# A change to a kernel

A Trainium2 kernel in raw Bass. Each change is traced through the code before it is run; then its result is given, and at the end why.

## The inputs

From the reference program:

~~~python
kernel_name = 'mk_adaln_d1_jaxref_r8_b87bcb'
_drawn_inputs = setup_inputs
def setup_inputs(seed: int=0):
    np.random.seed(seed)
    _w = jnp.asarray
    def _L0_attn_setup():
        import jax, jax.numpy as jnp
        import numpy as np
        NHEAD = 8
        ATTN_EPS = 1e-06
        LN_EPS = 1e-05
        def _layernorm(y, g, b):
            mu = jnp.mean(y, axis=-1, keepdims=True)
            var = jnp.var(y, axis=-1, keepdims=True)
            return (y - mu) * jax.lax.rsqrt(var + LN_EPS) * g + b
        key = jax.random.key(seed)
        ks = jax.random.split(key, 6)
        B, L, D = (2, 1024, 128)
        s = 1.0 / np.sqrt(D)
        return {'x': jax.random.normal(ks[0], (B, L, D), jnp.float32), 'Wq': jax.random.normal(ks[1], (D, D), jnp.float32) * s, 'Wm': jax.random.normal(ks[2], (D, D), jnp.float32) * s, 'W1': jax.random.normal(ks[3], (D, 2 * D), jnp.float32) * s, 'W2': jax.random.normal(ks[4], (2 * D, D), jnp.float32) * (1.0 / np.sqrt(2 * D)), 'g1': jnp.ones((D,), jnp.float32), 'b1': jnp.zeros((D,), jnp.float32), 'g2': jnp.ones((D,), jnp.float32), 'b2': jnp.zeros((D,), jnp.float32)}
    _L0_attn_in = _L0_attn_setup()
    def _L0_ffn_setup():
        import jax, jax.numpy as jnp
        import numpy as np
        key = jax.random.key(seed)
        k0, k1, k2, k3 = jax.random.split(key, 4)
        B, S, D, F, E = (8, 256, 128, 256, 8)
        x = jax.random.normal(k0, (B, S, D), dtype=jnp.float32)
        Wg = jax.random.normal(k1, (D, E), dtype=jnp.float32) * 0.02
        W1 = jax.random.normal(k2, (E, D, F), dtype=jnp.float32) * 0.02
        W2 = jax.random.normal(k3, (E, F, D), dtype=jnp.float32) * 0.02
        return {'x': x, 'Wg': Wg, 'W1': W1, 'W2': W2}
    _L0_ffn_in = _L0_ffn_setup()
    _L0_c = _w((lambda *s: np.random.randn(*s).astype(np.float32) * 0.05)(2, 128))
    _L0_wmod = _w((lambda *s: np.random.randn(*s).astype(np.float32) * 0.05)(128, 6 * 128) * 128 ** (-0.5))
    _d = {'L0_attn_x': _L0_attn_in['x'], 'L0_attn_Wq': _L0_attn_in['Wq'], 'L0_attn_Wm': _L0_attn_in['Wm'], 'L0_attn_W1': _L0_attn_in['W1'], 'L0_attn_W2': _L0_attn_in['W2'], 'L0_attn_g1': _L0_attn_in['g1'], 'L0_attn_b1': _L0_attn_in['b1'], 'L0_attn_g2': _L0_attn_in['g2'], 'L0_attn_b2': _L0_attn_in['b2'], 'L0_ffn_Wg': _L0_ffn_in['Wg'], 'L0_ffn_W1': _L0_ffn_in['W1'], 'L0_ffn_W2': _L0_ffn_in['W2'], 'L0_c': _L0_c, 'L0_wmod': _L0_wmod}
    _x0 = _d['L0_attn_x']
    _d['L0_attn_x'] = jax.random.normal(jax.random.fold_in(jax.random.key(seed), 1), (2, 2048, 128), dtype=_x0.dtype)
    del _x0
    return _d
def setup_inputs(seed=0):
    import zlib
    import numpy as np
    out = dict(_drawn_inputs(seed))
    spreads = {'L0_attn_g1': (1.0, 0.2),
     'L0_attn_b1': (0.0, 0.334),
     'L0_attn_g2': (1.0, 0.2),
     'L0_attn_b2': (0.0, 0.332)}
    factors = {'L0_ffn_Wg': 8.0, 'L0_ffn_W1': 8.0, 'L0_ffn_W2': 8.0}
    for name, (base, spread) in spreads.items():
        noise = np.random.default_rng([zlib.crc32(name.encode()), seed]).standard_normal(out[name].shape)
        drawn = base * np.exp(spread * noise) if base else spread * noise
        out[name] = jnp.asarray(drawn.astype(out[name].dtype))
    for name, factor in factors.items():
        out[name] = (out[name] * factor).astype(out[name].dtype)
    return out
~~~

## The kernel

This version passes the check below. Parts that the changes do not touch are left out, as marked.

~~~python
from contextlib import ExitStack
import concourse.bass as bass
from concourse import mybir
F32 = mybir.dt.float32
BF16 = mybir.dt.bfloat16
I32 = mybir.dt.int32
ALU = mybir.AluOpType
ACT = mybir.ActivationFunctionType
AX = mybir.AxisListType
P = 128
B, L, D = 2, 2048, 128
H, HD = 8, 16
E, F = 8, 256
CAP = B * L // E
TB = L // P
NT = B * TB
GT = 4
# ... lines 18 to 22 left out
BITS = 3
HALF = 15
ROUNDS = HALF // BITS
NC = 2 ** BITS
DV = 5
EARLY = 4
NI = NT + E - 1
R = 16
RO = 12
# ... lines 32 to 39 stand in the diff
            return ctx.enter_context(nc.psum_tensor(name, [P, 512], F32))
        def sem(name):
            return ctx.enter_context(nc.semaphore(name))
        x_sb = sb("x_sb", [P, NT, D])
# ... lines 44 to 48 left out
        wg = sb("wg", [P, E]); wmod_sb = sb("wmod_sb", [P, 6 * D]); cT = sb("cT", [P, B])
        rows = sb("rows", [P, 4, D])
        wmT = sb("wmT", [P, D])
        wmx = sb("wmx", [P, D + F])
# ... lines 53 to 63 stand in the diff
        gaR = sb("gaR", [P, B, D]); gbR = sb("gbR", [P, B, D]); sgn = sb("sgn", [P, B, D]); modr = sb("modr", [P, B, 5 * D])
        rA = sb("rA", [P, B, D]); rB = sb("rB", [P, B, D]); rC = sb("rC", [P, B, D]); rD = sb("rD", [P, B, D])
        cbR = sb("cbR", [P, B, D]); dgb = sb("dgb", [P, D])
# ... lines 67 to 70 left out
        gts = sb("gts", [P, B, P]); kvt = sb("kvt", [P, B, P]); mall = sb("mall", [P, B, D + F])
        z = sb("z", [P, 2, GT * H]); qp = sb("qp", [P, 2, W]); qT = sb("qT", [P, 2, W])
        hid = sb("hid", [P, 2, 2, W]); ssq = sb("ssq", [P, 2, 2 * GT]); yv = sb("yv", [P, 2, 2 * GT]); yr = sb("yr", [P, 2, 2 * GT])
# ... lines 74 to 87 stand in the diff
        inv = sb("inv", [P, 3, NI]); idf = sb("idf", [P, NT])
        gidx = sb("gidx", [P, NT], I32)
        flag = sb("flag", [P, NT]); wslot = sb("wslot", [P, NI])
        expf = sb("expf", [P, B, TB]); item = sb("item", [P, NT])
        endi = sb("endi", [P, E], I32); enext = sb("enext", [P, E]); eplus = sb("eplus", [P, E])
        eidf = sb("eidf", [P, NI]); eid = sb("eid", [P, NI], I32)
        tilf = sb("tilf", [P, NI]); tsl = sb("tsl", [P, NI], I32)
# ... lines 95 to 97 left out
        def take(name, width):
            at = used[name]
            used[name] = at + width
            return spaces[name][:, at:at + width]
# ... lines 102 to 113 left out
        junk = hT[:, :, :].rearrange("p a c -> p (a c)").bitcast(BF16).rearrange("p (n c) -> p n c", c=B * P)
# ... lines 115 to 117 left out
        pT, pF, pQ0, pQ1, pH0, pH1, pG, pL = (psum(n) for n in ("pT", "pF", "pQ0", "pQ1", "pH0", "pH1", "pG", "pL"))
        pQ, pH, pGL = (pQ0, pQ1), (pH0, pH1), (pG, pL)
        names = """ld_c ld_mod ld_attn ld_moe consts
            silu_exp silu_done mod_cols cols_ready mod_rows rows_read wmT_ready wmT_done wmw1_ready wmx_done qb_ready prep_done rows_done
            stats1 rs1 xn1 tx hT_done q_ready neg_done exp_done feat_done tf ft_done gt_done acc_done
# ... lines 123 to 129 stand in the diff
        S = {n: sem(n) for n in names}
        ld_x = [sem(f"ld_x{g}") for g in range(G)]
        gathered = [sem(f"gathered{k}") for k in range(R)]
        scattered = [sem(f"scattered{k}") for k in range(RO)]
        block = ctx.enter_context(nc.Block())
        def bgroup(t, g):
            return t[:, g * GT:(g + 1) * GT, :]
        def row4(r):
            return r.unsqueeze(1).to_broadcast([P, GT, D])
# ... lines 139 to 163 left out
        def _(gp):
            n = 0
            def link(ins):
                nonlocal n
                n += 1
                ins.then_inc(S["pool"], 1)
                gp.wait_ge(S["pool"], n)
            gp.memset(ident[:, :], 0.0)
            gp.memset(ones[:, :], 1.0)
            gp.memset(onesb[:, :], 1.0)
            gp.memset(same16[:, :], 1.0)
# ... lines 175 to 184 stand in the diff
            gp.affine_select(out=ident[:, :], in_=ident[:, :], compare_op=ALU.not_equal, fill=1.0, base=0,
# ... lines 186 to 191 stand in the diff
            gp.iota(eplus[:, :], pattern=[[1, E]], base=1, channel_multiplier=0, allow_small_or_imprecise_dtypes=True)
            gp.iota(iota[:, :], pattern=[[1, P]], base=0, channel_multiplier=0, allow_small_or_imprecise_dtypes=True)
            gp.iota(iotaj[:, :], pattern=[[1, NI]], base=0, channel_multiplier=0, allow_small_or_imprecise_dtypes=True)
            for b in range(B):
                gp.iota(val[:, 0, b * TB:(b + 1) * TB], pattern=[[0, TB]], base=b * L, channel_multiplier=TB,
# ... lines 197 to 209 stand in the diff
            def rs_a(g):
                gp.wait_ge(S["stats1"], g + 1)
                rsqrt(rs[:, g, :], mv[:, g, :, 1], ve[:, g, :], 1.0, LN_EPS, GT).then_inc(S["rs1"], 1)
# ... lines 213 to 225 left out
            def qprime(g):
# ... lines 227 to 230 left out
                gp.tensor_tensor(qp[:, g % 2, :].rearrange("p (t c) -> p t c", c=HD),
                                 bgroup(feat, g).rearrange("p t (h c) -> p (t h) c", c=HD),
                                 z[:, g % 2, :].unsqueeze(2).to_broadcast([P, GT * H, HD]), ALU.mult).then_inc(S["qp_done"], 1)
# ... lines 234 to 257 left out
            gp.wait_ge(S["keys"], 1)
# ... lines 259 to 262 left out
            for q in range(POOLQ, 4):
                for t in range(q * nq, (q + 1) * nq):
                    last = gp.tensor_scalar(ohlo[:, t, :], iota[:, :], lo[:, t:t + 1], None, ALU.is_equal)
                last.then_inc(S["lo_ready"], 1)
            gp.wait_ge(S["slots_done"], 1)
            gp.wait_ge(S["tab_done"], 16 * 2 * G)
            def gather(t):
                gp.indirect_dma_start(row[:, t % R, :], None, table[:, :], bass.IndirectOffsetOnAxis(gidx[:, t:t + 1], 0),
                                      bounds_check=B * L - 1, oob_is_err=False).then_inc(gathered[t % R], 16)
# ... lines 272 to 283 left out
        def _(act):
# ... lines 285 to 290 left out
            act.activation(ec[:, :], cT[:, :], ACT.Exp, scale=-1.0).then_inc(S["silu_exp"], 1)
            act.wait_ge(S["cols_ready"], 1)
            def a_hT(g):
# ... lines 294 to 297 left out
                act.activation(hT[:, g % 2, :], pT[:, :], ACT.Identity, bias=colm[:, 0, b:b + 1],
                               scale=colm[:, 1, b:b + 1]).then_inc(S["hT_done"], 1)
            def a_exp(g):
# ... lines 301 to 303 left out
                act.activation(ex[:, g % 2, :], pQ[g % 2][:, :], ACT.Relu, scale=-1.0).then_inc(S["neg_done"], 1)
                act.wait_ge(S["neg_done"], g + 1)
                act.activation(ex[:, g % 2, :], ex[:, g % 2, :], ACT.Exp, scale=-1.0).then_inc(S["exp_done"], 1)
            def a_ft(g):
                act.wait_ge(S["tf"], g + 1)
                act.copy(bgroup(feat, g), pF[:, :].rearrange("p (t d) -> p t d", d=D)).then_inc(S["ft_done"], 1)
            def a_gts(b):
                act.wait_ge(S["gt_done"], GB * (b + 1))
                act.copy(gts[:, b, :], pGL[b][:, 0:P]).then_inc(S["gts_done"], 1)
            def a_mall(b):
                act.wait_ge(S["mall_ready"], b + 1)
                act.copy(mall[:, b, :], pH1[:, 0:D + F]).then_inc(S["mall_done"], 1)
            for s in range(G + 3):
                if s < G:
                    a_hT(s)
                if s == 0:
                    act.wait_ge(S["mod_rows"], 1)
                    lv = pL[:, :].rearrange("p (b n) -> p b n", b=B)
                    for b in range(B):
                        act.copy(modr[:, b, 0:4 * D], pH[b][:, :])
                    act.activation(cbR[:, :, :], lv[:, :, 0:D], ACT.Identity, bias=ones[:, 0:1])
                    act.copy(modr[:, :, 4 * D:5 * D], lv[:, :, D:2 * D]).then_inc(S["rows_read"], 1)
# ... lines 326 to 333 left out
            def a_qT(g):
# ... lines 335 to 337 left out
                act.copy(qT[:, g % 2, :], pF[:, :]).then_inc(S["qT_done"], 1)
# ... lines 339 to 343 left out
            def a_square(g, k, ready, done):
# ... lines 345 to 347 left out
                for t in range(GT):
                    last = act.activation(sqj[:, g % 2, k * GT + t, :], pQ[k][:, t * D:(t + 1) * D], ACT.Square,
                                          accum_out=ssq[:, g % 2, k * GT + t:k * GT + t + 1])
                last.then_inc(S[done], 1)
            def a_h2(g):
# ... lines 353 to 356 left out
                act.activation(h2T[:, g % 2, :], pT[:, :], ACT.Identity, bias=colm[:, 2, b:b + 1],
                               scale=colm[:, 3, b:b + 1]).then_inc(S["h2_done"], 1)
# ... lines 359 to 370 left out
            act.wait_ge(S["lmax"], 1)
            act.activation(pe_[:, :, :, :].rearrange("p b e t -> p (b e t)"), m1[:, :, :, :].rearrange("p b e t -> p (b e t)"),
                           ACT.Exp).then_inc(S["exp2"], 1)
            for n in range(2 * ROUNDS):
                k = n // ROUNDS
                act.wait_ge(S["keys"], k + 1)
                if n:
                    act.wait_ge(S["digits"], 2 * n)
                keys = (khi, klo)[k]
                for j in range(DV, NC):
# ... lines 381 to 386 stand in the diff
            def a_w(i):
                e = act.value_load(eid[0:1, i:i + 1], min_val=0, max_val=E - 1)
                act.copy(wcur[:, i % RW:i % RW + 1, :], ew[:, bass.ds(e, 1), 0:F]).then_inc(S["w_done"], 1)
# ... lines 390 to 407 left out
        def _(te):
            te.wait_ge(S["consts"], 1)
            te.wait_ge(S["silu_done"], 1)
            te.wait_ge(S["ld_mod"], 16)
            for n, j in enumerate((0, 1, 3, 4)):
                mm = te.matmul(pG[:, 2 * n:2 * n + 2], wmod_sb[:, j * D:(j + 1) * D], siluT[:, :], start=True, stop=True)
            mm.then_inc(S["mod_cols"], 1)
            te.wait_ge(S["silu_done"], 2)
            def p_tx(g):
# ... lines 417 to 419 left out
                for t in range(GT):
                    mm = te.transpose(pT[:, t * P:(t + 1) * P], xn[:, g, t, :], ident[:, :])
                mm.then_inc(S["tx"], 1)
# ... lines 423 to 427 left out
            def p_tf(g):
# ... lines 429 to 431 left out
                for t in range(GT):
                    mm = te.transpose(pF[:, t * P:(t + 1) * P], featT[:, (g * GT + t) * P:(g * GT + t + 1) * P], ident[:, :])
                mm.then_inc(S["tf"], 1)
            def p_gt(g):
                b = g // GB
                te.wait_ge(S["ft_done"], g + 1)
                for t in range(GT):
                    mm = te.matmul(pGL[b][:, 0:P], xn[:, g, t, :], feat[:, g * GT + t, :],
                                   start=(g % GB == 0 and t == 0), stop=(g % GB == GB - 1 and t == GT - 1))
                mm.then_inc(S["gt_done"], 1)
# ... lines 442 to 451 left out
            for s in range(G + 3):
                if s < G:
                    p_tx(s)
                if s == 0:
# ... lines 456 to 459 left out
                    mm.then_inc(S["mod_rows"], 1)
# ... lines 461 to 470 left out
                if s == 5:
                    te.wait_ge(S["rows_read"], 1)
                    te.transpose(pH0[:, 0:P], wm[:, :], ident[:, :]).then_inc(S["wmT_ready"], 1)
                    for b in range(B):
                        mm = te.matmul(pH1[:, b * P:(b + 1) * P], saB[:, b, :], wq[:, :], start=True, stop=True)
                    mm.then_inc(S["qb_ready"], 1)
# ... lines 477 to 483 left out
            def p_den(g):
# ... lines 485 to 490 left out
                mm.then_inc(S["den_ready"], 1)
            def p_tq(g):
# ... lines 493 to 495 left out
                for t in range(GT):
                    mm = te.transpose(pF[:, t * P:(t + 1) * P], qp[:, g % 2, t * P:(t + 1) * P], ident[:, :])
                mm.then_inc(S["tq"], 1)
            def p_y1(g):
# ... lines 500 to 505 left out
                for t in range(GT):
                    mm = te.matmul(pQ0[:, t * D:(t + 1) * D], qT[:, g % 2, t * P:(t + 1) * P], mall[:, b, 0:D],
                                   start=True, stop=True)
                mm.then_inc(S["y1_ready"], 1)
# ... lines 510 to 514 left out
                for f in range(2):
                    mm = te.matmul(pH[f][:, :], mall[:, b, D + f * P:D + (f + 1) * P], qT[:, g % 2, :], start=True, stop=True)
                mm.then_inc(S["m1_ready"], 1)
            def p_y2(g):
# ... lines 519 to 522 left out
                for t in range(GT):
                    for f in range(2):
                        mm = te.matmul(pQ1[:, t * D:(t + 1) * D], hid[:, g % 2, f, t * P:(t + 1) * P], w2[:, f, :],
                                       start=(f == 0), stop=(f == 1))
                mm.then_inc(S["y2_ready"], 1)
            def p_tx3(g):
# ... lines 529 to 531 left out
                for t in range(GT):
                    mm = te.transpose(pT[:, t * P:(t + 1) * P], xn[:, g, t, :], ident[:, :])
                mm.then_inc(S["tx3"], 1)
            def p_lg(g):
                te.wait_ge(S["h2_done"], g + 1)
                for t in range(GT):
                    k = g * GT + t
                    mm = te.matmul(pL[:, k * E:(k + 1) * E], h2T[:, g % 2, t * P:(t + 1) * P], wg[:, :], start=True, stop=True)
                mm.then_inc(S["lg_ready"], 1)
# ... lines 541 to 555 left out
            te.wait_ge(S["probs"], 1)
            for b in range(B):
                mm = te.transpose(pT[:, b * P:(b + 1) * P], pr[:, b, :, :].rearrange("p e t -> p (e t)"), ident[:, :])
            mm.then_inc(S["prt_ready"], 1)
# ... lines 560 to 589 stand in the diff
                if q >= POOLQ:
                    te.wait_ge(S["lo_ready"], q - POOLQ + 1)
                mm = te.matmul(pG[:, 0:2 * NT], ohlo[:, t, :], ohi[:, t, :, :].rearrange("p v j -> p (v j)"),
                               start=(t == 0), stop=(t == NT - 1))
            mm.then_inc(S["inv_ready"], 1)
            def p_xt(t):
                te.wait_ge(gathered[t % R], 16 * (t // R + 1))
                te.transpose((pT, pF)[t % 2][:, 0:P], row[:, t % R, 0:D], ident[:, :]).then_inc(S["xt_ready"], 1)
            def p_up(i):
# ... lines 599 to 601 left out
                for f in range(2):
                    mm = te.matmul(pH[i % 2][:, f * P:(f + 1) * P], wcur[:, i % RW, f * P:(f + 1) * P],
                                   xt[:, bass.ds(k, 1), :], start=True, stop=True)
                mm.then_inc(S["up_ready"], 1)
            def p_down(i):
# ... lines 607 to 609 left out
                for f in range(2):
                    mm = te.matmul(pQ[i % 2][:, 0:D], eh[:, i % 2, f * P:(f + 1) * P], ew[:, bass.ds(e, 1), F + f * D:F + (f + 1) * D],
                                   start=(f == 0), stop=(f == 1))
                mm.then_inc(S["y_ready"], 1)
# ... lines 614 to 619 left out
            for t in range(NT):
                mm = te.matmul(pL[:, 0:3 * NI], ohlo[:, t, :], ohw[:, t, :, :].rearrange("p v j -> p (v j)"),
                               start=(t == 0), stop=(t == NT - 1))
            mm.then_inc(S["inv_ready"], 1)
# ... lines 624 to 630 left out
        def _(dve):
            n = 0
            def link(ins):
                nonlocal n
                n += 1
                ins.then_inc(S["dve"], 1)
                dve.wait_ge(S["dve"], n)
            def stats(g, ready):
                for t in range(GT):
                    last = dve.bn_stats(bn[:, g, t, :], x_sb[:, g * GT + t, :])
                link(last)
                for t in range(GT):
                    last = dve.bn_aggr(mv[:, g, t, :], bn[:, g, t, :])
                return last.then_inc(S[ready], 1)
            def normalise(g):
                for t in range(GT):
                    last = dve.tensor_scalar(xn[:, g, t, :], x_sb[:, g * GT + t, :], mv[:, g, t, 0:1],
                                             rs[:, g, t:t + 1], ALU.subtract, ALU.mult)
# ... lines 649 to 655 left out
            def v_feat(g):
                dve.wait_ge(S["exp_done"], g + 1)
                dve.scalar_tensor_tensor(featT[:, g * W:(g + 1) * W], pQ[g % 2][:, :], 0.0, ex[:, g % 2, :], ALU.max, ALU.add,
                                         accum_out=ksp[:, g:g + 1]).then_inc(S["feat_done"], 1)
            v_stats1(0)
            v_stats1(1)
            dve.wait_ge(S["consts"], 1)
# ... lines 663 to 671 left out
            last.then_inc(S["silu_done"], 1)
# ... lines 673 to 677 left out
            dve.tensor_scalar(saB[:, 1, :], ones[:, :], colm[:, 0, 1:2], None, ALU.mult).then_inc(S["cols_ready"], 1)
# ... lines 679 to 712 left out
            def prep_gb():
# ... lines 714 to 716 left out
                last.then_inc(S["rows_done"], 1)
                clamp(gbR[:, :, :], modr[:, :, 4 * D:5 * D])
                dve.tensor_tensor(dgb[:, :], gbR[:, 1, :], gbR[:, 0, :], ALU.subtract)
            def v_ksum(b):
# ... lines 721 to 723 left out
                dve.tensor_scalar(kdiag[:, b, :], ident[:, :], ksum[:, b:b + 1], None, ALU.mult).then_inc(S["ks_done"], 1)
            def v_kvt(b):
                dve.wait_ge(S["kv_ready"], b + 1)
                dve.tensor_tensor(kvt[:, b, :], pH0[:, 0:P], same16[:, :], ALU.mult).then_inc(S["kvt_done"], 1)
# ... lines 728 to 758 left out
            def v_u1(g):
                dve.wait_ge(S["sq1"], g + 1)
                dve.tensor_tensor(u1[:, g % 3], pQ0[:, :].rearrange("p (t d) -> p t d", d=D), row4(rB[:, g // GB, :]),
# ... lines 762 to 766 left out
            def v_x1(g):
                dve.wait_ge(S["yr_done"], g + 1)
                dve.wait_ge(S["acc_done"], g + 1)
                for u, n in ((u1[:, g % 3], 0), (u2[:, g % 2], GT)):
                    for t in range(GT):
                        x1 = x_sb[:, g * GT + t, :]
                        last = dve.scalar_tensor_tensor(x1, u[:, t, :], yr[:, g % 2, n + t:n + t + 1], x1, ALU.mult, ALU.add)
                    if n == 0:
                        link(last)
                last.then_inc(S["x1_done"], 1)
# ... lines 777 to 798 left out
            def flat(t):
                return t[:, :, :, :].rearrange("p b e t -> p (b e t)")
            def over_e(t, op, src):
                return dve.tensor_reduce(t, src.rearrange("p b e t -> p b t e"), AX.X, op)
            def b_et(t):
                return t[:, :, :].unsqueeze(2).to_broadcast([P, B, E, TB])
            def be_(t):
                return t[:, :, :].unsqueeze(3).to_broadcast([P, B, E, TB])
            dve.wait_ge(S["lg_ready"], G)
            lg = pL[:, 0:NT * E].rearrange("p (b t e) -> p b e t", b=B, e=E)
            link(over_e(mx[:, :, :], ALU.max, lg))
            for b in range(B):
                last = dve.tensor_tensor(m1[:, b], lg[:, b], mx[:, b, :].unsqueeze(1).to_broadcast([P, E, TB]), ALU.subtract)
            last.then_inc(S["lmax"], 1)
            dve.wait_ge(S["exp2"], 1)
            link(over_e(sm[:, :, :], ALU.add, pe_[:, :, :, :]))
            link(dve.reciprocal(sm[:, :, :], sm[:, :, :]))
# ... lines 816 to 904 stand in the diff
            dve.tensor_copy(hi[:, :], hii[:, :]).then_inc(S["slot_ready"], 1)
            dve.wait_ge(S["slot_ready"], 1)
            nq = NT // 4
            for q in range(4):
                ts = slice(q * nq, (q + 1) * nq)
                if q < POOLQ:
                    dve.tensor_tensor(ohlo[:, ts, :], iota[:, :].unsqueeze(1).to_broadcast([P, nq, P]),
                                      lo[:, ts].unsqueeze(2).to_broadcast([P, nq, P]), ALU.is_equal)
                link(dve.tensor_tensor(ohhi[:, ts, :], iotaj[:, 0:NT].unsqueeze(1).to_broadcast([P, nq, NT]),
                                       hi[:, ts].unsqueeze(2).to_broadcast([P, nq, NT]), ALU.is_equal))
                for v in range(2):
                    last = dve.tensor_tensor(ohi[:, ts, v, :], ohhi[:, ts, :],
# ... lines 917 to 923 stand in the diff
                                   enext[:, :].unsqueeze(1).to_broadcast([P, NI, E]), ALU.is_ge))
            link(dve.tensor_reduce(eidf[:, :], ecmp[:, :, :], AX.X, ALU.add))
            link(dve.tensor_scalar(eid[:, :], eidf[:, :], float(E - 1), None, ALU.min))
            link(dve.tensor_tensor(tilf[:, :], iotaj[:, :], eidf[:, :], ALU.subtract))
            link(dve.tensor_scalar(tsl[:, :], tilf[:, :], float(NT - 1), None, ALU.min))
            dve.tensor_scalar(tsl[:, :], tsl[:, :], R - 1, None, ALU.bitwise_and).then_inc(S["items_done"], 1)
            dve.wait_ge(S["items_done"], 1)
            dve.wait_ge(S["inv_ready"], 1)
            link(dve.tensor_copy(inv[:, 0:2, 0:NT], pG[:, 0:2 * NT].rearrange("p (v j) -> p v j", v=2)))
# ... lines 933 to 940 stand in the diff
            link(dve.tensor_tensor(ohit[:, :, :], iotaj[:, :].unsqueeze(1).to_broadcast([P, NT, NI]),
                                   item[:, :].unsqueeze(2).to_broadcast([P, NT, NI]), ALU.is_equal))
            for v in range(3):
                last = dve.tensor_tensor(ohw[:, :, v, :], ohit[:, :, :], val[:, 2 + v, :].unsqueeze(2).to_broadcast([P, NT, NI]),
                                         ALU.mult)
            last.then_inc(S["ohw_ready"], 1)
# ... lines 947 to 949 left out
            link(dve.tensor_copy(inv[:, :, :].rearrange("p v j -> p (v j)"), pL[:, 0:3 * NI]))
# ... lines 951 to 969 left out
            for k in range(2):
                dve.memset(dig[:, k:k + 1], 0.0).then_inc(S["y_free"], 1)
# ... lines 972 to 979 left out
def kernel(**inputs):
# ... lines 981 to 990 left out
    table = nc.dram_tensor("table_dram", (B * L, 2 * D), F32, kind="Internal").ap()
    out = nc.dram_tensor("out_dram", (B, L, D), F32, kind="ExternalOutput").ap()
# ... lines 993 to 995 left out
~~~

## The check

Each version is built for the chip and then run in the instruction-level simulator with its race detector on. The run must end, and the outputs must be finite and agree with the reference within bounds. A version can fail by a data race, a semaphore race, a deadlock, NaN or inf, wrong values, a read of memory that it has not written, or a refusal by the build. The simulator fills memory that was never written with NaN and refuses most reads of bytes that still belong to an earlier tile. The race detector takes semaphore waits and drains, with what follows from them, as order. Queue order serves between TensorE's matmuls and transposes, except in the row-tile case below; on another engine it does not order a compute instruction's write after an earlier compute instruction's read, whatever the distance. It also counts as data races, when nothing orders them, two engines on one PSUM bank and 32-partition quadrant, reads included; two matmuls from different row tiles of one tiling mode into one bank and quadrant; and two Pool instructions in which different Q7 cores both read or both write the same 16 partitions, the cores being counted from each operand's start partition. A wait on an engine's compute instruction covers its earlier compute instructions. Most reads of SBUF or PSUM bytes last written under another tensor's name are refused, padding included.

## Change 1, to the kernel above

~~~diff
--- before.py
+++ after.py
@@ -32,8 +32,12 @@
 RW = 4
 LAG = E - 1
 POOLQ = 3
+LOW = 1 << HALF
+BIG = 8193
+TINY = 2.0 ** -120
 def build(nc, x, Wq, Wm, W1, W2, g1, b1, g2, b2, Wg, EW1, EW2, c, wmod, table, out):
     with ExitStack() as ctx:
+        ctx.enter_context(nc.allow_low_precision(reason="sums kept in bf16 are whole numbers up to 256, which it holds exactly"))
         def sb(name, shape, dt=F32):
             return ctx.enter_context(nc.sbuf_tensor(name, shape, dt))
         def psum(name):
@@ -53,11 +57,13 @@
         wqm = sb("wqm", [P, B, D])
         qbias = sb("qbias", [P, B, D])
         ident = sb("ident", [P, P]); ones = sb("ones", [P, P]); same16 = sb("same16", [P, P])
-        before = sb("before", [P, P], BF16); onesb = sb("onesb", [P, P], BF16)
-        neghalf = sb("neghalf", [P, 8]); steps = sb("steps", [P, ROUNDS + 1]); jc = sb("jc", [P, NC])
-        half16 = sb("half16", [P, P]); c16 = sb("c16", [P, NC - DV]); iota = sb("iota", [P, P], BF16)
+        before = sb("before", [P, P], BF16); bmo = sb("bmo", [P, P], BF16); onesb = sb("onesb", [P, P], BF16)
+        neghalf = sb("neghalf", [P, 8]); srow = sb("srow", [P, 2, ROUNDS, NC]); jst = sb("jst", [P, 2, ROUNDS, NC])
+        jc = sb("jc", [P, NC])
+        same16b = sb("same16b", [P, P], BF16); fill = sb("fill", [P, NC - 1], BF16); shift = sb("shift", [P, 2, B * E], BF16)
+        blockE = sb("blockE", [P, B * E], BF16); rev = sb("rev", [P, B, E, TB], BF16); iota = sb("iota", [P, P], BF16)
         iotaj = sb("iotaj", [P, NI])
-        eidx = sb("eidx", [P, E]); segmask = sb("segmask", [P, NT * E])
+        eidx = sb("eidx", [P, E]); segmask = sb("segmask", [P, NT * E], BF16)
         ec = sb("ec", [P, B]); siluT = sb("siluT", [P, B]); siluB = sb("siluB", [P, B, P])
         colm = sb("colm", [P, 4, B])
         saB = sb("saB", [P, B, P])
@@ -74,14 +80,15 @@
         u1 = sb("u1", [P, 3, GT, D]); u2 = sb("u2", [P, 2, GT, D]); t2 = sb("t2", [P, GT, D]); t1 = sb("t1", [P, GT, D])
         sqj = sb("sqj", [P, 2, 2 * GT, D], BF16)
         mx = sb("mx", [P, B, TB]); pr = sb("pr", [P, B, E, TB]); pe_ = sb("pe_", [P, B, E, TB]); sm = sb("sm", [P, B, TB])
-        prT = sb("prT", [P, B * P]); khi = sb("khi", [P, B * P]); ki = sb("ki", [P, B * P], I32); klo = sb("klo", [P, B * P])
-        cur = sb("cur", [P, 2, NC]); pre = sb("pre", [P, NC]); cnt = sb("cnt", [P, NC]); dig = sb("dig", [P, NC - 1])
-        thr0 = sb("thr0", [P, 1])
-        digit = sb("digit", [P, 1]); thi = sb("thi", [P, 2], I32); thd = sb("thd", [P, P]); thr = sb("thr", [P, P])
-        gt_b = sb("gt_b", [P, B, E, TB], BF16); eq = sb("eq", [P, B, E, TB]); scan = sb("scan", [P, B, E, TB])
-        rsum = sb("rsum", [P, B, E], BF16); base = sb("base", [P, B, E]); cgt = sb("cgt", [P, E])
-        sel = sb("sel", [P, B, E, TB]); m1 = sb("m1", [P, B, E, TB]); m2 = sb("m2", [P, B, E, TB]); anys = sb("anys", [P, B, TB])
-        tot = sb("tot", [P, E]); toti = sb("toti", [P, E], I32); ntile = sb("ntile", [P, E]); tend = sb("tend", [P, E])
+        prT = sb("prT", [P, B * P]); khi = sb("khi", [P, B * P]); ki = sb("ki", [P, 2, B * P], I32); klo = sb("klo", [P, B * P])
+        cur = sb("cur", [P, 2, NC]); pre = sb("pre", [P, NC]); cnt = sb("cnt", [P, NC], BF16); dig = sb("dig", [P, NC - 1])
+        over = sb("over", [P, 1]); sover = sb("sover", [P, 1], BF16)
+        digit = sb("digit", [P, 1]); thi = sb("thi", [P, 2], I32);
+        gt_b = sb("gt_b", [P, B, E, TB], BF16); eq = sb("eq", [P, B, E, TB], BF16); scan = sb("scan", [P, B, E, TB], BF16)
+        csum = sb("csum", [P, E * B], BF16); prc = sb("prc", [P, B, E, TB])
+        sel = sb("sel", [P, B, E, TB]); m1 = sb("m1", [P, B, E, TB]); m2 = sb("m2", [P, B, E, TB])
+        oh = sb("oh", [P, E, B, TB], BF16); rank = sb("rank", [P, E, B, TB], BF16); place = sb("place", [P, E, B, TB]); cand = sb("cand", [P, B, E, TB], BF16); first = sb("first", [P, B, TB], BF16)
+        wt = sb("wt", [P, NT]); tend = sb("tend", [P, E])
         posi = sb("posi", [P, NT], I32); loi = sb("loi", [P, NT], I32); hii = sb("hii", [P, NT], I32)
         lo = sb("lo", [P, NT]); hi = sb("hi", [P, NT])
         val = sb("val", [P, 5, NT], BF16)
@@ -123,7 +130,7 @@
             ks_done gts_done kv_ready kvt_done mall_ready mall_done
             den_ready z_done qp_done tq qT_done y1_ready m1_ready relu0 relu1 y2_ready sq1 sq2 u1_done u2_done yr_done x1_done
             stats3 rs3 xn3 tx3 h2_done lg_ready
-            lmax exp2 probs prt_ready counts totals keys diagT thr_ready gt_ready cgt_ready rsum_ready base_ready
+            lmax exp2 probs prt_ready counts totals keys low_ready klo_ready over_ready sover_ready thr_bits thr_ready rsum_ready base_ready
             tab_done h2t_done acounts
             rank_ready rbase_ready slot_ready lo_ready hi_ready inv_ready ohw_ready slots_done items_done
             w_done xt_ready xt_done up_ready eh_done y_ready y_free gsel_done o_done digits dve pool""".split()
@@ -175,10 +182,15 @@
             gp.memset(before[:, :], 1.0)
             gp.memset(neghalf[:, :], -0.5)
             gp.memset(segmask[:, :], 1.0)
-            gp.memset(half16[:, :], -0.5)
-            gp.memset(c16[:, :], float(NT // 2))
-            for k in range(ROUNDS + 1):
-                gp.memset(steps[:, k:k + 1], float(NC) ** (ROUNDS - 1 - k))
+            gp.memset(same16b[:, :], 1.0)
+            gp.memset(bmo[:, :], 0.0)
+            gp.memset(blockE[:, :], -0.5)
+            gp.memset(fill[:, 0:DV - 1], 0.0)
+            gp.memset(fill[:, DV - 1:NC - 1], 4.0)
+            gp.memset(shift[:, 0, :], (BIG - CAP - 1 + 16 * P) / P)
+            gp.memset(shift[:, 1, :], -1.0 / P)
+            for e in range(E):
+                gp.memset(rev[:, :, e, :], float(E - e))
             for k in range(NC):
                 gp.memset(jc[:, k:k + 1], float(k))
             link(gp.memset(rowm[:, 0:1], 0.0))
@@ -186,6 +198,13 @@
                              pattern=[[-1, P]], channel_multiplier=1)
             gp.affine_select(out=before[:, :], in_=before[:, :], compare_op=ALU.is_gt, fill=0.0, base=0,
                              pattern=[[1, P]], channel_multiplier=-1)
+            gp.affine_select(out=bmo[:, :], in_=bmo[:, :], compare_op=ALU.is_gt, fill=-1.0, base=0,
+                             pattern=[[1, P]], channel_multiplier=-1)
+            for bb in range(B):
+                link(gp.affine_select(out=blockE[:, bb * E:(bb + 1) * E], in_=blockE[:, bb * E:(bb + 1) * E], compare_op=ALU.is_ge, fill=0.0,
+                                      base=0, pattern=[[-HD, E]], channel_multiplier=1))
+                gp.affine_select(out=blockE[:, bb * E:(bb + 1) * E], in_=blockE[:, bb * E:(bb + 1) * E], compare_op=ALU.is_ge, fill=0.0,
+                                 base=HD - 1, pattern=[[HD, E]], channel_multiplier=-1)
             gp.affine_select(out=segmask[:, :], in_=segmask[:, :], compare_op=ALU.not_equal, fill=0.0, base=0,
                              pattern=[[0, B * E], [1, TB]], channel_multiplier=0)
             gp.iota(eidx[:, :], pattern=[[1, E]], base=0, channel_multiplier=0, allow_small_or_imprecise_dtypes=True)
@@ -197,13 +216,21 @@
                         allow_small_or_imprecise_dtypes=True)
                 gp.iota(val[:, 1, b * TB:(b + 1) * TB], pattern=[[1, TB]], base=0, channel_multiplier=0,
                         allow_small_or_imprecise_dtypes=True)
-            for m in (half16, same16):
+            for m in (same16b, same16):
                 blocks = m[:, :].rearrange("p (h c) -> p h c", c=HD)
                 link(gp.affine_select(out=blocks, in_=blocks, compare_op=ALU.is_ge, fill=0.0, base=0,
                                       pattern=[[-HD, H], [0, HD]], channel_multiplier=1))
                 last = gp.affine_select(out=blocks, in_=blocks, compare_op=ALU.is_ge, fill=0.0, base=HD - 1,
                                         pattern=[[HD, H], [0, HD]], channel_multiplier=-1)
             last.then_inc(S["consts"], 1)
+            for k, unit in enumerate((LOW, 1)):
+                for r in range(ROUNDS):
+                    step = float(NC ** (ROUNDS - 1 - r) * unit)
+                    gp.memset(srow[:, k, r, :], step)
+                    gp.tensor_scalar(jst[:, k, r, :], jc[:, :], step, 0.0, ALU.mult, ALU.add)
+            gp.tensor_scalar(cur[:, 0, :], jc[:, :], float(NC ** (ROUNDS - 1) * LOW), -0.5 * LOW, ALU.mult, ALU.add)
+            gp.tensor_scalar(cur[:, 1, :], jc[:, :], float(NC ** (ROUNDS - 1)), 0.5 * LOW - 0.5, ALU.mult, ALU.add)\
+              .then_inc(S["consts"], 1)
             def rsqrt(dst, src, tmp, scale, eps, width):
                 link(gp.tensor_scalar(tmp, src, scale, eps, ALU.mult, ALU.add))
                 return gp.tensor_tensor(dst, tmp, neghalf[:, 0:width], ALU.pow)
@@ -381,6 +408,12 @@
                     last = act.activation(junk[:, j, :], keys[:, :], ACT.Sign, bias=cur[:, k, j:j + 1], scale=-1.0,
                                           accum_out=cnt[:, j:j + 1])
                 last.then_inc(S["acounts"], 1)
+                if n == 0:
+                    act.wait_ge(S["low_ready"], 1)
+                    act.copy(klo[:, :], ki[:, 1, :]).then_inc(S["klo_ready"], 1)
+            act.wait_ge(S["over_ready"], 1)
+            act.activation(junk[:, 0, :], klo[:, :], ACT.Sign, bias=over[:, 0:1], scale=-1.0, accum_out=sover[:, 0:1])\
+               .then_inc(S["sover_ready"], 1)
             def a_xt(t):
                 act.wait_ge(S["xt_ready"], t + 1)
                 act.copy(xt[:, t % R, :], (pT, pF)[t % 2][:, 0:P]).then_inc(S["xt_done"], 1)
@@ -560,30 +593,30 @@
             for n in range(2 * ROUNDS):
                 if n:
                     te.wait_ge(S["digits"], 2 * n)
-                te.matmul(pG[:, DV - 1:NC - 1], ones[:, :], c16[:, :], start=True, stop=False, skip_group_check=True)
+                te.matmul(pG[:, 0:NC - 1], onesb[:, :], fill[:, :], start=True, stop=False, skip_group_check=True)
                 te.wait_ge(S["acounts"], n + 1)
-                te.matmul(pG[:, DV - 1:NC - 1], half16[:, :], cnt[:, DV:NC], start=False, stop=True, skip_group_check=True)
                 te.wait_ge(S["counts"], n + 1)
-                te.matmul(pG[:, 0:DV - 1], same16[:, :], cnt[:, 1:DV], start=True, stop=True,
+                te.matmul(pG[:, 0:NC - 1], same16b[:, :], cnt[:, 1:NC], start=False, stop=True,
                           skip_group_check=True).then_inc(S["totals"], 1)
-            te.wait_ge(S["diagT"], 1)
-            te.matmul(pG[:, 0:P], ones[:, :], thd[:, :], start=True, stop=True).then_inc(S["thr_ready"], 1)
-            te.wait_ge(S["gt_ready"], 1)
-            te.matmul(pF[:, 0:B * P], onesb[:, :], gt_b[:, :, :, :].rearrange("p b e t -> p (b e t)"),
-                      start=True, stop=True).then_inc(S["cgt_ready"], 1)
+            te.matmul(pL[:, 0:B * E], onesb[:, :], shift[:, 0, :], start=True, stop=False, skip_group_check=True)
+            te.wait_ge(S["thr_bits"], 1)
+            te.matmul(pG[:, 0:E], thi[:, 0:1].bitcast(F32).to_broadcast([P, P]), ident[:, 0:P:HD], start=True, stop=True)\
+              .then_inc(S["thr_ready"], 1)
+            te.wait_ge(S["sover_ready"], 1)
+            te.matmul(pL[:, 0:B * E], sover[:, 0:1].to_broadcast([P, P]), blockE[:, :], start=False, stop=False, skip_group_check=True)
             te.wait_ge(S["rsum_ready"], 1)
-            te.matmul(pL[:, 0:B * E], before[:, :], rsum[:, :, :].rearrange("p b e -> p (b e)"), start=True, stop=False,
+            te.matmul(pL[:, 0:B * E], before[:, :], scan[:, :, :, TB - 1].rearrange("p b e -> p (b e)"), start=False, stop=False,
                       skip_group_check=True)
-            te.matmul(pL[:, E:2 * E], onesb[:, :], rsum[:, 0, :], start=False, stop=True,
+            te.matmul(pL[:, E:2 * E], onesb[:, :], scan[:, 0, :, TB - 1], start=False, stop=True,
                       skip_group_check=True).then_inc(S["base_ready"], 1)
+            te.matmul(pF[:, 0:B * E], onesb[:, :], shift[:, 1, :], start=True, stop=False, skip_group_check=True)
             te.wait_ge(S["rank_ready"], 1)
-            te.matmul(pL[:, 0:B * E], before[:, :], rsum[:, :, :].rearrange("p b e -> p (b e)"), start=True, stop=False,
+            te.matmul(pF[:, 0:B * E], bmo[:, :], rank[:, :, :, TB - 1].rearrange("p e b -> p (e b)"), start=False, stop=False,
                       skip_group_check=True)
-            te.matmul(pL[:, E:2 * E], onesb[:, :], rsum[:, 0, :], start=False, stop=True, skip_group_check=True)
-            for b in range(B):
-                mm = te.matmul(pL[:, 2 * E:3 * E], onesb[:, :], rsum[:, b, :], start=(b == 0), stop=(b == B - 1),
-                               skip_group_check=True)
-            mm.then_inc(S["rbase_ready"], 1)
+            te.matmul(pF[:, 0:B * E], onesb[:, :], csum[:, :], start=False, stop=True,
+                      skip_group_check=True).then_inc(S["rbase_ready"], 1)
+            te.matmul(pQ0[:, 0:E], onesb[:, :], csum[:, B - 1:B * E:B], start=True, stop=True,
+                      skip_group_check=True).then_inc(S["rbase_ready"], 1)
             for t in range(NT):
                 q = t // (NT // 4)
                 te.wait_ge(S["hi_ready"], q + 1)
@@ -816,89 +849,73 @@
             for b in range(B):
                 last = dve.tensor_tensor(pr[:, b], pe_[:, b], sm[:, b, :].unsqueeze(1).to_broadcast([P, E, TB]), ALU.mult)
             last.then_inc(S["probs"], 1)
+            dve.wait_ge(S["probs"], 1)
+            dve.tensor_scalar(flat(prc), flat(pr), 2.0 ** -100, None, ALU.max)
             dve.wait_ge(S["prt_ready"], 1)
-            link(dve.tensor_copy(prT[:, :], pT[:, 0:B * P]))
-            bits = prT[:, :].bitcast(I32)
-            link(dve.tensor_scalar(ki[:, :], bits, HALF, None, ALU.logical_shift_right))
-            link(dve.tensor_copy(khi[:, :], ki[:, :]))
-            link(dve.tensor_scalar(ki[:, :], bits, (1 << HALF) - 1, None, ALU.bitwise_and))
-            link(dve.tensor_copy(klo[:, :], ki[:, :]))
+            bits = pT[:, 0:B * P].bitcast(I32)
+            link(dve.tensor_scalar(ki[:, 0, :], bits, ((1 << 30) - 1) & -LOW, None, ALU.bitwise_and))
+            dve.wait_ge(S["consts"], 2)
+            dve.tensor_copy(khi[:, :], ki[:, 0, :]).then_inc(S["keys"], 1)
+            dve.wait_ge(S["keys"], 1)
             def search(keys, k):
-                dve.tensor_scalar(cur[:, k, :], jc[:, :], steps[:, 0:1], -0.5, ALU.mult, ALU.add).then_inc(S["keys"], 1)
-                dve.wait_ge(S["keys"], k + 1)
                 for r in range(ROUNDS):
                     n = k * ROUNDS + r
-                    if n:
-                        dve.wait_ge(S["totals"], n)
                     for j in range(1, DV):
-                        last = dve.tensor_scalar(junk[:, j, :], keys, cur[:, k, j:j + 1], None, ALU.is_ge, ALU.add,
+                        last = dve.tensor_scalar(junk[:, j, :], keys, cur[:, k, j:j + 1], None, ALU.is_lt, ALU.add,
                                                  accum_out=cnt[:, j:j + 1])
                     last.then_inc(S["counts"], 1)
-                    dve.scalar_tensor_tensor(pre[:, :], jc[:, :], steps[:, r + 1:r + 2],
-                                             cur[:, k, 0:1].to_broadcast([P, NC]), ALU.mult, ALU.add)
+                    if r + 1 < ROUNDS:
+                        dve.tensor_scalar(pre[:, :], jst[:, k, r + 1, :], cur[:, k, 0:1], None, ALU.add)
+                    else:
+                        dve.tensor_copy(pre[:, 0:1], cur[:, k, 0:1])
+                    if n == 0:
+                        dve.tensor_scalar(ki[:, 1, :], bits, LOW - 1, None, ALU.bitwise_and).then_inc(S["low_ready"], 1)
                     dve.wait_ge(S["totals"], n + 1)
-                    dve.tensor_scalar(dig[:, :], pG[:, 0:NC - 1], CAP - 0.5, None, ALU.is_ge, ALU.add,
-                                      accum_out=digit[:, :]).then_inc(S["digits"], 1)
+                    dve.scalar_tensor_tensor(dig[:, :], pG[:, 0:NC - 1], (B * L - CAP) + 0.5, srow[:, k, r, 0:NC - 1], ALU.is_lt, ALU.mult,
+                                             accum_out=digit[:, :]).then_inc(S["digits"], 1)
                     dve.wait_ge(S["digits"], 2 * n + 1)
-                    dve.scalar_tensor_tensor(cur[:, k, :], digit[:, 0:1].to_broadcast([P, NC]),
-                                             steps[:, r:r + 1], pre[:, :], ALU.mult, ALU.add).then_inc(S["digits"], 1)
+                    wide = NC if r + 1 < ROUNDS else 1
+                    dve.tensor_scalar(cur[:, k, 0:wide], pre[:, 0:wide], digit[:, 0:1], None, ALU.add).then_inc(S["digits"], 1)
                     dve.wait_ge(S["digits"], 2 * n + 2)
             search(khi[:, :], 0)
-            link(dve.tensor_scalar(thr0[:, :], cur[:, 0, 0:1], 0.5, None, ALU.add))
-            link(dve.tensor_scalar(khi[:, :], khi[:, :], thr0[:, 0:1], 65536.0, ALU.subtract, ALU.mult))
-            link(dve.tensor_tensor(klo[:, :], khi[:, :], klo[:, :], ALU.add))
+            dve.tensor_scalar(thi[:, 0:1], cur[:, 0, 0:1], 0.5 * LOW, None, ALU.add)
+            dve.wait_ge(S["klo_ready"], 1)
+            dve.scalar_tensor_tensor(klo[:, :], khi[:, :], cur[:, 0, 0:1], klo[:, :], ALU.subtract, ALU.add).then_inc(S["keys"], 1)
+            dve.wait_ge(S["keys"], 2)
             search(klo[:, :], 1)
-            link(dve.tensor_scalar(thi[:, :], cur[:, :, 0], 0.5, None, ALU.add))
-            link(dve.tensor_scalar(thi[:, 0:1], thi[:, 0:1], HALF, None, ALU.logical_shift_left))
-            link(dve.tensor_tensor(thi[:, 0:1], thi[:, 0:1], thi[:, 1:2], ALU.bitwise_or))
-            dve.tensor_scalar(thd[:, :], ident[:, :], thi[:, 0:1].bitcast(F32), None, ALU.mult).then_inc(S["diagT"], 1)
+            link(dve.tensor_scalar(thi[:, 1:2], cur[:, 1, 0:1], 0.5 - 0.5 * LOW, None, ALU.add))
+            dve.tensor_tensor(thi[:, 0:1], thi[:, 0:1], thi[:, 1:2], ALU.bitwise_or).then_inc(S["thr_bits"], 1)
+            dve.tensor_scalar(over[:, :], cur[:, 1, 0:1], 1.0, None, ALU.add).then_inc(S["over_ready"], 1)
+            def flat_e(t):
+                return t[:, :, :, :].rearrange("p e b t -> p (e b t)")
+            def psum_e(at):
+                return at.unsqueeze(1).unsqueeze(3).to_broadcast([P, B, E, TB])
+            def psum_be(at):
+                return at.rearrange("p (b e) -> p b e", b=B).unsqueeze(3).to_broadcast([P, B, E, TB])
             dve.wait_ge(S["thr_ready"], 1)
-            link(dve.tensor_copy(thr[:, :], pG[:, 0:P]))
-            tb = thr[:, :].unsqueeze(1).to_broadcast([P, B, P])
-            pf = pr[:, :, :, :].rearrange("p b e t -> p b (e t)")
-            dve.tensor_tensor(gt_b[:, :, :, :].rearrange("p b e t -> p b (e t)"), pf, tb, ALU.is_gt).then_inc(S["gt_ready"], 1)
-            link(dve.tensor_tensor(eq[:, :, :, :].rearrange("p b e t -> p b (e t)"), pf, tb, ALU.is_equal))
-            link(dve.tensor_tensor_scan(flat(scan), segmask[:, :], flat(eq), 0.0, ALU.mult, ALU.add))
-            dve.tensor_copy(rsum[:, :, :], scan[:, :, :, TB - 1]).then_inc(S["rsum_ready"], 1)
-            dve.wait_ge(S["rsum_ready"], 1)
-            link(dve.tensor_tensor(flat(scan), flat(scan), flat(eq), ALU.subtract))
-            dve.wait_ge(S["cgt_ready"], 1)
-            link(dve.tensor_reduce(base[:, :, :], pF[:, 0:B * P].rearrange("p (b e t) -> p b e t", b=B, e=E), AX.X, ALU.add))
-            link(dve.tensor_tensor(cgt[:, :], base[:, 0, :], base[:, 1, :], ALU.add))
+            link(dve.tensor_tensor(eq[:, :, :, :], pr[:, :, :, :], psum_e(pG[:, 0:E]), ALU.is_equal))
+            dve.tensor_tensor_scan(flat(scan), segmask[:, :], flat(eq), 0.0, ALU.mult, ALU.add).then_inc(S["rsum_ready"], 1)
+            link(dve.tensor_tensor(gt_b[:, :, :, :], pr[:, :, :, :], psum_e(pG[:, 0:E]), ALU.is_gt))
+            link(dve.scalar_tensor_tensor(flat(m1), flat(gt_b), 2.0, flat(eq), ALU.mult, ALU.add))
+            link(dve.scalar_tensor_tensor(flat(m2), flat(m1), float(BIG), flat(scan), ALU.mult, ALU.subtract))
             dve.wait_ge(S["base_ready"], 1)
-            link(dve.tensor_tensor(base[:, :, :], pL[:, 0:B * E].rearrange("p (b e) -> p b e", b=B),
-                                   cgt[:, :].unsqueeze(1).to_broadcast([P, B, E]), ALU.add))
-            link(dve.tensor_tensor(m1[:, :, :, :], scan[:, :, :, :], be_(base), ALU.add))
-            link(dve.scalar_tensor_tensor(flat(m2), flat(m1), CAP - 0.5, flat(eq), ALU.is_lt, ALU.mult))
-            link(dve.tensor_tensor(flat(sel), flat(m2), flat(gt_b), ALU.add))
-            link(over_e(anys[:, :, :], ALU.max, sel[:, :, :, :]))
-            for b in range(B):
-                last = dve.scalar_tensor_tensor(m1[:, b], sel[:, b], 1.0, anys[:, b, :].unsqueeze(1).to_broadcast([P, E, TB]),
-                                                ALU.subtract, ALU.mult)
-            link(last)
-            link(dve.scalar_tensor_tensor(flat(m1), flat(m1), 2.0, flat(pr), ALU.mult, ALU.add))
+            link(dve.tensor_tensor(sel[:, :, :, :], psum_be(pL[:, 0:B * E]), m2[:, :, :, :], ALU.is_lt))
+            link(dve.scalar_tensor_tensor(flat(m1), flat(sel), TINY, flat(prc), ALU.max, ALU.mult))
             link(over_e(mx[:, :, :], ALU.max, m1[:, :, :, :]))
-            link(dve.tensor_tensor(m2[:, :, :, :], m1[:, :, :, :], b_et(mx), ALU.is_lt))
-            for b in range(B):
-                last = dve.scalar_tensor_tensor(m2[:, b], m2[:, b], float(E), eidx[:, :].unsqueeze(2).to_broadcast([P, E, TB]),
-                                                ALU.mult, ALU.add)
-            link(last)
-            link(over_e(expf[:, :, :], ALU.min, m2[:, :, :, :]))
-            link(dve.tensor_tensor(m1[:, :, :, :], m2[:, :, :, :], b_et(expf), ALU.is_equal))
-            oh = m1
-            link(dve.tensor_tensor_scan(flat(scan), segmask[:, :], flat(oh), 0.0, ALU.mult, ALU.add))
-            dve.tensor_copy(rsum[:, :, :], scan[:, :, :, TB - 1]).then_inc(S["rank_ready"], 1)
-            wt = mx[:, :, :].rearrange("p b t -> p (b t)")
+            link(dve.tensor_tensor(cand[:, :, :, :], m1[:, :, :, :], b_et(mx), ALU.is_ge))
+            link(dve.tensor_tensor(flat(cand), flat(cand), flat(rev), ALU.mult))
+            link(over_e(first[:, :, :], ALU.max, cand[:, :, :, :]))
+            link(dve.tensor_tensor(oh[:, :, :, :].rearrange("p e b t -> p b e t"), cand[:, :, :, :], b_et(first), ALU.is_equal))
+            link(dve.tensor_tensor_scan(flat_e(rank), segmask[:, :], flat_e(oh), 0.0, ALU.mult, ALU.add))
+            dve.tensor_tensor_scan(csum[:, :], onesb[:, 0:B * E], flat_e(rank)[:, TB - 1:NT * E:TB], 0.0, ALU.mult, ALU.add)\
+               .then_inc(S["rank_ready"], 1)
+            dve.tensor_scalar(expf[:, :, :], first[:, :, :], -1.0, float(E), ALU.mult, ALU.add)
             dve.wait_ge(S["rbase_ready"], 1)
-            link(dve.tensor_copy(tot[:, :], pL[:, 2 * E:3 * E]))
-            link(dve.tensor_tensor_scan(tend[:, :], ones[:, 0:E], tot[:, :], 0.0, ALU.mult, ALU.add))
-            link(dve.tensor_tensor(tot[:, :], tend[:, :], tot[:, :], ALU.subtract))
-            link(dve.tensor_tensor(base[:, :, :], pL[:, 0:B * E].rearrange("p (b e) -> p b e", b=B),
-                                   tot[:, :].unsqueeze(1).to_broadcast([P, B, E]), ALU.add))
-            link(dve.tensor_tensor(m2[:, :, :, :], scan[:, :, :, :], be_(base), ALU.add))
-            link(dve.tensor_tensor(flat(m2), flat(m2), flat(oh), ALU.mult))
-            link(over_e(sm[:, :, :], ALU.add, m2[:, :, :, :]))
-            link(dve.tensor_scalar(posi[:, :], sm[:, :, :].rearrange("p b t -> p (b t)"), -1.0, None, ALU.add))
+            link(dve.tensor_tensor(flat_e(place).rearrange("p (s t) -> p s t", t=TB), flat_e(rank).rearrange("p (s t) -> p s t", t=TB),
+                                   pF[:, 0:B * E].unsqueeze(2).to_broadcast([P, B * E, TB]), ALU.add))
+            link(dve.tensor_tensor(flat_e(place), flat_e(place), flat_e(oh), ALU.mult))
+            link(dve.tensor_reduce(posi[:, :].rearrange("p (b t) -> p b t", b=B), place[:, :, :, :].rearrange("p e b t -> p b t e"),
+                                   AX.X, ALU.add))
             dve.tensor_scalar(loi[:, :], posi[:, :], P - 1, None, ALU.bitwise_and)
             link(dve.tensor_scalar(hii[:, :], posi[:, :], 7, None, ALU.logical_shift_right))
             dve.tensor_copy(lo[:, :], loi[:, :])
@@ -917,7 +934,8 @@
                                              val[:, v, ts].unsqueeze(2).to_broadcast([P, nq, NT]), ALU.mult)
                 last.then_inc(S["hi_ready"], 1)
             dve.tensor_tensor(item[:, :], hi[:, :], expf[:, :, :].rearrange("p b t -> p (b t)"), ALU.add)
-            link(dve.tensor_copy(endi[:, :], tend[:, :]))
+            dve.wait_ge(S["rbase_ready"], 2)
+            link(dve.tensor_scalar(endi[:, :], pQ0[:, 0:E], 0.5, None, ALU.add))
             link(dve.tensor_scalar(endi[:, :], endi[:, :], 7, None, ALU.logical_shift_right))
             link(dve.tensor_tensor(enext[:, :], endi[:, :], eplus[:, :], ALU.add))
             link(dve.tensor_tensor(ecmp[:, :, :], iotaj[:, :].unsqueeze(2).to_broadcast([P, NI, E]),
@@ -933,8 +951,11 @@
             link(dve.tensor_tensor(idf[:, :], inv[:, 0, 0:NT], inv[:, 1, 0:NT], ALU.add))
             dve.tensor_copy(gidx[:, :], idf[:, :]).then_inc(S["slots_done"], 1)
             dve.tensor_scalar(flag[:, :], idf[:, :], float(L), None, ALU.is_ge)
-            link(dve.tensor_copy(val[:, 2, :], wt))
-            link(dve.tensor_tensor(lo[:, :], wt, val[:, 2, :], ALU.subtract))
+            mxf = mx[:, :, :].rearrange("p b t -> p (b t)")
+            link(dve.scalar_tensor_tensor(wt[:, :], mxf, 2.0 ** -110, mxf, ALU.is_lt, ALU.mult))
+            link(dve.scalar_tensor_tensor(wt[:, :], wt[:, :], 1.0 / TINY, mxf, ALU.mult, ALU.add))
+            link(dve.tensor_copy(val[:, 2, :], wt[:, :]))
+            link(dve.tensor_tensor(lo[:, :], wt[:, :], val[:, 2, :], ALU.subtract))
             link(dve.tensor_copy(val[:, 3, :], lo[:, :]))
             link(dve.tensor_tensor(hi[:, :], lo[:, :], val[:, 3, :], ALU.subtract))
             link(dve.tensor_copy(val[:, 4, :], hi[:, :]))
~~~

### Trace

1. The hunks in order.
- Header: LOW=32768, BIG=8193, TINY, and `allow_low_precision`.
- Constants: bmo, srow, jst, same16b, fill, shift, blockE and rev are new. half16, c16 and steps go. segmask becomes bf16.
- Work tiles: ki has two planes. cnt, eq and scan are bf16. over, sover, csum, prc, oh, rank, place, cand, first and wt are new. thd, thr, rsum, base, anys, cgt and tot go.
- Semaphores: low_ready, klo_ready, over_ready, sover_ready and thr_bits are new. diagT, gt_ready and cgt_ready go.
- Pool: builds the constants and raises consts a second time.
- ACT: makes klo and sover.
- TensorE: counts in pG, threshold in pG, base in pL, ranks in pF, ends in pQ0.
- DVE: new search, selection, placement, `endi` from pQ0, wt from mx.

2. Pool constants. Are the memsets landed before the in-place selects? `link(gp.memset(rowm[:, 0:1], 0.0))` waits on pool and covers the earlier Pool work, jc included. In the blockE pair the first select is linked before the second. The result is -0.5 for 16e <= p <= 16e+15. bmo keeps 0 for m>k and is -1 elsewhere, so it equals before minus 1. srow, jst and cur precede the second consts increment, and DVE runs `dve.wait_ge(S["consts"], 2)` before raising keys. ACT reads cur only after keys. One engine makes both increments, in order. Closed.

3. First keys. `ki[:, 0, :]` is the pT bits masked with 0x3FFF8000; a probability up to 1.0 has bits 0x3F800000, below 2^30. khi is a multiple of 32768 with 15 significant bits, exact in fp32. cur for j=7 is 28671.5 * 32768, exact too. pT is read again for the low bits at n=0. Its next writer is `p_xt`, which waits on a gather, which waits on slots_done, much later on DVE. No overlap.

4. Counts. B*L=4096 and CAP=512. DVE columns 1..4 hold the per-partition count of keys below cur. same16b sums 16 partitions to LT, and fill adds 0; the test is LT < 3584.5. ACT columns 5..7 hold 2*lt-256; the sum is 2*LT-4096, and fill adds 4*128=512, giving 2*LT-3584. Below 3584.5 means LT <= 3584. Both forms say that at least 512 keys are at or above cur. Each cnt is a whole number of magnitude at most 256, which bf16 holds. fill has 4+3=7 columns, matching pG[:, 0:7].

5. Search semaphores. n=0: TensorE writes fill, waits acounts 1 and counts 1, then raises totals 1. DVE reads pG, raises digits 1, writes cur, raises digits 2. n=1 waits digits 2. Last, n=9: waits digits 18, totals 10, digits 20. cnt and cur are overwritten only after totals, which follows both readers. ACT after n=0 waits low_ready, which DVE raises after counts and before waiting totals; acounts 1 is already given. No cycle.

6. Does `accum_out=digit` sum? In `v_feat` the same instruction yields ksp with op1 add; here op1 is mult. The Trainium skill does not say which operator that accumulator uses. By the plain meaning of an accumulator output it adds: with steps 4096*LOW, the sum is count times step, as the search needs. This remains a small uncertainty. The next cur is jst(r+1) + cur0 + digit, correct; the last round writes only element 0 and nothing later reads the others.

7. Low search. klo becomes khi - cur0 + klo. With an equal high part it is 16384+low; one high step below gives at most 16383; one above gives at least 49152. The thresholds used run from 16384.5 to 49150.5, so the three groups stay apart. ACT wrote klo before `klo_ready`; DVE updates it, raises keys 2, and ACT's n=5 waits keys 2. thi[:, 0] is cur0+16384, the high bits; thi[:, 1] is cur1-16383.5, the low bits; the write of thi[:, 1] is linked before the OR, which raises thr_bits. Closed.

8. Threshold matmul. The stationary operand is thi with step 0, fp32; the moving one is ident every 16th column, fp32. Out[m,n]=thi[16n], the first partition of block n, the rest times zero with finite values. pG was last read by DVE before thr_bits. As TensorE operands both are SBUF with partitions from dim 0. sover broadcast with blockE is bf16 on both sides.

9. Selection arithmetic. Shift: (8193-512-1+2048)/128 = 76, exact in bf16, summing to 9728. sover adds 2048-LE, which is Cgt-2048. So pL = 7680+Cgt+earlier equals. For an equal entry m2 = 8193-scan, hence Cgt+earlier+scan <= 512. A greater entry has m2 >= 16370, above pL's bound of about 12288. A lesser entry has m2 <= 0. The b=1 columns get the b=0 totals from the extra matmul. pL's `start=True` covers the bank once, and the later ones accumulate. pL's logits were read before lmax. Closed.

10. Expert choice. Unselected entries scale by 2^-120; selected ones are at least 2^-100. A token with none selected has its largest probability at least 1/8, giving 2^-123, still normal, though smaller entries may vanish harmlessly. rev picks the lowest tied index; expf is 8 minus first. wt restores `mx * 2^120` when mx < 2^-110; the extra mx is negligible. NaN cannot come from it.

11. Placement. csum runs over 16 (e,b) segments, at most 32 in a partition. pF is the inclusive total less own rows at or after m, less 1; adding the inclusive rank gives a zero-based position. `place` reads one PSUM operand. scan and rank have no DVE writer after TensorE reads them. DVE finishes with pF before slots_done, so before `p_xt` can write it.

12. Ends. `endi` is the count plus 0.5, then shifted by 7. If the conversion rounds to nearest, an odd count may become one larger. Does that matter? The quotient changes only for a count of 127 modulo 128. Truncation leaves every count right. The conversion rule is not stated by the Trainium skill; with seven inner ends the harmful residue is unlikely. The read waits rbase_ready 2, and pQ0's next writer `p_down` needs eid, made from endi; its waits are among lines left out.

13. Neighbours on DVE. prc, expf and over are written without an immediate wait, but linked instructions or semaphore waits follow before their readers. `mx` is not rewritten before `mxf`. ACT's `junk[:, 0, :]` is a separate slot, 0, of the eight, and no one reads it. Growth in SBUF is a few KiB at most, offset by the removed tiles; the total cannot be formed.

14. Weighing. No certain fault was found. The residual risks are the accumulator operator in step 6, the rounding in step 12, and the builder's view of step-0 stationary operands. The riskiest new access is the second pT read during the search, closed by the slots_done chain before `p_xt`. The forecast is a pass.

Verdict before the run: it passes the check (chance of passing: 77 in 100).

### Result

The version passed the check.

## Why change 1 passed

A near version failed with a data race:

~~~text
PsumBankConflict: PSUM bank conflict (core 0): DVE READ(pF) and the earlier PE WRITE(pF) both use PSUM bank 1, partitions 0-31, and nothing orders them: the earlier instruction is PE instruction #393 and engine DVE is only synchronized with PE instructions through #392.
Prior Instruction I-2347 :  PE Matmult out=[dt.float32@pF_set+16:[[512, 128], [1, 8]]] in=[dt.bfloat16@csum_set+1:[[16, 128], [2, 8]], dt.bfloat16@onesb_set:[[128, 128], [1, 128]]] start_tensor_calc=True stop_tensor_calc=True tile_size=(128, 128) tile_position=(0, 0)  update:S[rbase_ready]++1
[cut]
~~~

From that version to this one:

~~~diff
--- before.py
+++ after.py
@@ -616,5 +616,5 @@
             te.matmul(pF[:, 0:B * E], onesb[:, :], csum[:, :], start=False, stop=True,
                       skip_group_check=True).then_inc(S["rbase_ready"], 1)
-            te.matmul(pF[:, B * E:(B + 1) * E], onesb[:, :], csum[:, B - 1:B * E:B], start=True, stop=True,
+            te.matmul(pQ0[:, 0:E], onesb[:, :], csum[:, B - 1:B * E:B], start=True, stop=True,
                       skip_group_check=True).then_inc(S["rbase_ready"], 1)
             for t in range(NT):
@@ -936,5 +936,5 @@
             dve.tensor_tensor(item[:, :], hi[:, :], expf[:, :, :].rearrange("p b t -> p (b t)"), ALU.add)
             dve.wait_ge(S["rbase_ready"], 2)
-            link(dve.tensor_scalar(endi[:, :], pF[:, B * E:(B + 1) * E], 0.5, None, ALU.add))
+            link(dve.tensor_scalar(endi[:, :], pQ0[:, 0:E], 0.5, None, ALU.add))
             link(dve.tensor_scalar(endi[:, :], endi[:, :], 7, None, ALU.logical_shift_right))
             link(dve.tensor_tensor(enext[:, :], endi[:, :], eplus[:, :], ALU.add))
~~~

The place that could most easily break is the DVE read of pF for `place`. `dve.wait_ge(S["rbase_ready"], 1)` covers TensorE only through the matmul with `csum[:, :]`. TensorE goes straight on to the ends matmul, which raises the second increment and may still be writing during that read. In this version it writes `pQ0[:, 0:E]`, another bank, and `endi` reads pQ0 only after `dve.wait_ge(S["rbase_ready"], 2)`.

In the near version the same matmul wrote `pF[:, B * E:(B + 1) * E]`: columns 16 to 23, disjoint from columns 0 to 15 that `place` reads, but in one bank. The message names that write (`pF_set+16`, PE #393) and a DVE read of pF, with DVE synchronised only through #392. The DVE read is not identified by id; it is the `place` addition, the only DVE read of pF between the wait for 1 and the wait for 2, which the `endi` read follows.

The deciding rule is in the Trainium skill's PSUM page and in the message: two engines on one bank and quadrant must be ordered, even at different columns. The kernel before the change kept all of this in pL and raised `rbase_ready` once, after the last matmul.

The trace in hindsight. Step 12 came closest: it noted the wait for `rbase_ready` 2 and asked about pQ0's next writer. No step asked why the ends matmul needs a bank other than the one DVE is reading after the first increment. Step 11 tested pF only against `p_xt`, and step 14 chose the second pT read as the riskiest access, so the closest risk went untested.

Step 6 guessed that `digit` accumulates by addition, and step 12 left the rounding of `endi` open and rested pQ0's later reuse on left-out lines. The pass settles for the simulator that the search sums work; the rounding caused no visible error on these inputs. Neither is settled for a chip.

To carry over. When one wait is split so that a reader starts after the first of several matmuls, check that every later matmul not yet waited for writes another PSUM bank or quadrant, or is itself ordered after the read; disjoint columns of the same bank and quadrant still conflict.
